# A change to a kernel

A Trainium2 kernel in raw Bass. Each change is traced through the code before it is run; then its result is given, and at the end why.

## The inputs

The reference program's inputs, by name, type and shape:

~~~text
L0_attn_x: float32 [16, 512, 128]
L0_attn_basis: float32 [128, 128]
L0_attn_q_coeffs: float32 [32, 128]
L0_attn_k_coeffs: float32 [32, 128]
L0_attn_v_coeffs: float32 [32, 128]
L0_attn_o_coeffs: float32 [32, 128]
L0_attn_decay_logit: float32 []
L0_attn_out_scale: float32 []
L0_ffn_router_w: float32 [128, 4]
L0_ffn_router_b: float32 [4]
L0_ffn_load_balancer: float32 [4]
L0_ffn_sw_w1: float32 [128, 512]
L0_ffn_sw_w3: float32 [128, 512]
L0_ffn_sw_w2: float32 [512, 128]
L0_ffn_me_eq_w: float32 [128, 128]
L0_ffn_me_eq_b: float32 [128]
L0_ffn_me_wv: float32 [128, 128]
L0_ffn_me_bv: float32 [128]
L0_ffn_me_wo: float32 [128, 128]
L0_ffn_me_bo: float32 [128]
L0_ffn_me_c1w: float32 [128, 256]
L0_ffn_me_c1b: float32 [256]
L0_ffn_me_c2w: float32 [256, 128]
L0_ffn_me_c2b: float32 [128]
L0_ffn_ce_syn_w: float32 [128, 128]
L0_ffn_ce_syn_b: float32 [128]
L0_ffn_ce_wv: float32 [128, 128]
L0_ffn_ce_bv: float32 [128]
L0_ffn_ce_wo: float32 [128, 128]
L0_ffn_ce_bo: float32 [128]
L0_ffn_ce_n1g: float32 [128]
L0_ffn_ce_n1b: float32 [128]
L0_ffn_ce_f1w: float32 [128, 256]
L0_ffn_ce_f1b: float32 [256]
L0_ffn_ce_f2w: float32 [256, 128]
L0_ffn_ce_f2b: float32 [128]
L0_ffn_ce_n2g: float32 [128]
L0_ffn_ce_n2b: float32 [128]
L0_ffn_ce_gen_w: float32 [128, 128]
L0_ffn_ce_gen_b: float32 [128]
L0_ffn_ml_w1: float32 [128, 512]
L0_ffn_ml_b1: float32 [512]
L0_ffn_ml_w2: float32 [512, 128]
L0_ffn_ml_b2: float32 [128]
~~~

## The kernel

This version passes the check below. Parts that the changes do not touch are left out, as marked.

~~~python
from contextlib import ExitStack
import concourse.bass as bass
from concourse import mybir
F32 = mybir.dt.float32
F32R = mybir.dt.float32r
I32 = mybir.dt.int32
ALU = mybir.AluOpType
ACT = mybir.ActivationFunctionType
AX = mybir.AxisListType
P = 128
GROUPS = 16
T = 512
NT = T // P
PAIRS = GROUPS // 2
C = 32
E = 4
I = 512
EPS = 1e-5
DMA_INC = 16
LOADS = [
    [("ce_x0", P + 1), ("ce_wv", P), ("ce_wo", P)],
    [("basisT", P), ("qkT", 4 * C), ("vcT", C), ("ocT", C), ("router", E)],
# ... lines 23 to 27 left out
COL, LOAD_OF, SPAN = {}, {}, []
# ... lines 29 to 31 left out
    for _name, _width in _load:
# ... lines 33 to 36 left out
WCOLS = _at
VECS = ["me_bv", "me_bo", "me_c1b0", "me_c1b1", "ce_bv", "ce_bo", "n1g", "n1b", "f1b0", "f1b1", "f2b",
        "n2g", "n2b", "ml_b10", "ml_b11", "ml_b12", "ml_b13", "ml_b2"]
ROWS = {"gen_b": (0, P), "router_b": (P, E), "balancer": (P + E, E), "decay_logit": (P + 2 * E, 1),
        "out_scale": (P + 2 * E + 1, 1), "me_c2b": (P + 2 * E + 2, P)}
RCOLS = 2 * (P + E + 1)
SPLIT, _at = {}, 0
for _name, _width in (("w1", I), ("w3", I), ("ml", I), ("f1", 2 * P), ("f2", 2 * P), ("w2", I), ("me", 2 * P), ("qk", 4 * C)):
    SPLIT[_name] = _at
    _at += _width
SCOLS = _at
WEIGHT_SPLITS = [(SPLIT["w1"], "sw_w1", 2 * I), (SPLIT["ml"], "ml_w1", I + 2 * P), (SPLIT["f2"], "f2w", 2 * P + I)]
FIRST_SPLITS = 2
EX_BANK = {3: 0, 0: 1, 2: 1, 1: 0}
LOGW = P + E
TOKW = LOGW + 2 * C
B = 32
BEHIND = NT - 1
SWAPS = P // B
ZEROTH = BEHIND * P - 1
DIAGONALS = ZEROTH + 1 + 2 * P
UNITS = ["tok0", "tok1", "tok2", "tok3", "a0", "b0", "c0", "c1", "c2", "c3", "st", "sc",
         "a1", "b1", "f1_0", "f1_1", "a2", "b2", "a3", "b3", "e3", "f2", "m0", "m1"]
NU = len(UNITS)
BANKS = 4
assert 2 * NU % BANKS == 0
class Group:
    def __init__(self, pair, off):
        self.pair, self.off = pair, off
        self.par = off % 2
    def next(self):
        return Group(self.pair, self.off + 1)
    def prev(self):
        return Group(self.pair, self.off - 1)
    def count(self, per, n):
        return self.pair * (2 * per) + (self.off * per + n)
    def half(self, per, n):
        return self.pair * per + (self.off // 2 * per + n)
    def index(self):
        return self.pair * 2 + self.off
    def bank(self, unit):
        return (NU * self.off + UNITS.index(unit)) % BANKS
    def uses_before(self, unit):
        return self.pair * (2 * NU // BANKS) + (NU * self.off + UNITS.index(unit)) // BANKS
def two_more(g):
    return not (isinstance(g.pair, int) and g.pair == PAIRS - 1)
def wait(eng, sem, value):
    if not isinstance(value, int) or value > 0:
        eng.wait_ge(sem, value)
def build(nc: bass.Bass, x: bass.AP, weights: bass.AP, vecs: bass.AP, rows: bass.AP, out: bass.AP):
    with ExitStack() as ctx:
        def sb(name, shape, dt=F32):
            return ctx.enter_context(nc.sbuf_tensor(name, shape, dt))
        def sem(name):
            return ctx.enter_context(nc.semaphore(name))
        W = sb("W", [P, WCOLS])
        VEC = sb("VEC", [P, len(VECS)])
        ROW = sb("ROW", [P, RCOLS])
        WH = sb("WH", [P, SCOLS], F32R)
        WL = sb("WL", [P, SCOLS], F32R)
        TH = sb("TH", [P, TOKW], F32R)
        TL = sb("TL", [P, TOKW], F32R)
        tokb = sb("tokb", [P, P + E])
        ident = sb("ident", [P, P])
# ... lines 101 to 103 left out
        gen_bias = sb("gen_bias", [P, P])
        earlier = sb("earlier", [P, E, E])
        minus1 = sb("minus1", [P, NT])
        eps4 = sb("eps4", [P, NT])
        nhalf = sb("nhalf", [P, NT])
        mask = sb("mask", [P, P])
        reach = sb("reach", [BEHIND * C, BEHIND * P])
        depth = sb("depth", [P, 2])
        scaled = sb("scaled", [P, I])
        table_pick = sb("table_pick", [P, 1])
        decay = sb("decay", [P, 1])
        falling = sb("falling", [1, DIAGONALS])
        X = [sb(f"X{k}", [P, NT, P]) for k in range(2)]
        OUT = [sb(f"OUT{k}", [P, NT, P]) for k in range(2)]
        xn = sb("xn", [P, NT, P])
        xb = sb("xb", [P, NT, P])
        xh = [sb(f"xh{k}", [P, T], F32R) for k in range(2)]
        xl = [sb(f"xl{k}", [P, T], F32R) for k in range(2)]
        kv = sb("kv", [P, NT, 2 * C])
        kd = sb("kd", [P, BEHIND, C])
        qd = sb("qd", [BEHIND * C, BEHIND * P])
        state = sb("state", [BEHIND * C, C])
        foundh, foundl = (sb(name, [NT * C, P], F32R) for name in ("foundh", "foundl"))
        pl = sb("pl", [P, NT, P + E])
        n1 = sb("n1", [P, NT, P])
        Q = sb("Q", [3 * C, T], F32R)
        K = sb("K", [3 * C, T], F32R)
# ... lines 131 to 161 left out
        pr = sb("pr", [P, NT, P])
        e2 = sb("e2", [P, NT, P])
        gate = sb("gate", [P, 4, T])
        S = [ctx.enter_context(nc.psum_tensor(f"S{b}", [P, T], F32)) for b in range(BANKS)]
        TR = ctx.enter_context(nc.psum_tensor("TR", [P, T], F32))
        EX = [ctx.enter_context(nc.psum_tensor(f"EX{b}", [P, NT, P], F32)) for b in range(2)]
        ATT = ctx.enter_context(nc.psum_tensor("ATT", [P, NT, P], F32))
        LAST1 = [EX[EX_BANK[0]][:, 0, :], EX[EX_BANK[3]][:, 0, :], ATT[:, 0, :], S[0][:, 0:P]]
        qk_bank = ATT[:, :, :].rearrange("p t n -> p (t n)")
        turning = [nc.dram_tensor(f"turning{n}", (P, NT, P), F32, kind="Internal").ap() for n in range(2)]
# ... lines 172 to 176 left out
        fold_high = sem("fold_high")
# ... lines 178 to 180 left out
        mask_loaded = sem("mask_loaded")
# ... lines 182 to 198 left out
        x_kept = sem("x_kept")
        e3_kept = sem("e3_kept")
        x_high = sem("x_high")
        x_split = sem("x_split")
        qk_ready = sem("qk_ready")
        qk_high = sem("qk_high")
        qk_split = sem("qk_split")
        kv_taken = sem("kv_taken")
        kd_ready = sem("kd_ready")
        qd_ready = sem("qd_ready")
        found_ready = sem("found_ready")
        found_taken = sem("found_taken")
        found_low = sem("found_low")
# ... lines 212 to 237 left out
        u_read = sem("u_read")
# ... lines 239 to 243 left out
        def w(name, first=0, width=None):
            at, full = COL[name]
            return W[:, at + first:at + first + (full if width is None else width)]
        def vec(name):
            n = VECS.index(name)
            return VEC[:, n:n + 1]
        def row(name):
            at, width = ROWS[name]
            return ROW[:, at:at + width]
        ALL = [S[0], S[1], S[2], S[3], EX[0], EX[1], ATT]
        flat = [b[:, :] if len(b.shape) == 2 else b[:, :, :].rearrange("p t n -> p (t n)") for b in ALL]
        FIRST = ["ce1", "oT", "qkv", "ce", "ce_b"]
        MM = FIRST + ["me1", "gen", "me2", "gen_b", "me", "me_b"]
        TAKEN = [name for name in MM if name not in ("ce1", "oT")]
        SETUP_EX = {"me1": 1, "gen": 0, "me2": 1, "gen_b": 0, "me": 1, "me_b": 1}
        bank_of = [n % len(ALL) if n < len(FIRST) else ALL.index(EX[SETUP_EX[MM[n]]]) for n in range(len(MM))]
        def prod(name, rows_=P, cols=P):
            if name == "me_b":
                return flat[bank_of[MM.index("me")]][:, 2 * P:2 * P + 2]
            return flat[bank_of[MM.index(name)]][0:rows_, 0:cols]
        block = ctx.enter_context(nc.Block())
        def turns(eng, turn, tail):
            turn(Group(0, 0), True, False)
            turn(Group(0, 1), False, False)
            with eng.Fori(1, PAIRS - 1) as i:
                turn(Group(i, 0), False, False)
                turn(Group(i, 1), False, False)
            turn(Group(PAIRS - 1, 0), False, False)
            turn(Group(PAIRS - 1, 1), False, True)
            tail(Group(PAIRS - 1, 1))
        @block.sync
        def _(sp):
            def load_x(g):
                sp.dma_start(X[g.par][:, :, :], x[g.index()].rearrange("(t p) h -> p t h", p=P)) \
                    .then_inc(x_loaded[g.par], DMA_INC)
            load_x(Group(0, 0))
            for n, (a, b) in enumerate(SPAN):
                sp.dma_start(W[:, a:b], weights[:, a:b]).then_inc(w_loaded[n], DMA_INC)
            load_x(Group(0, 1))
            for name in ("gen_b", "me_c2b"):
                at, width = ROWS[name]
                sp.dma_start(row(name), rows[0:1, at:at + width].broadcast_to([P, width])) \
                    .then_inc(bias_rows_loaded, DMA_INC)
            sp.wait_ge(decay_step, DECAY_STEPS)
            diagonals = falling[:, :]
            source, start = diagonals.tensor, diagonals.offset + ZEROTH
            sp.dma_start(depth[:, :], bass.AP(source, start, [diagonals.ap[0], [-1, P], [1, 2]])) \
                .then_inc(depth_loaded, DMA_INC)
            sp.dma_start(mask[:, :], bass.AP(source, start + 1, [diagonals.ap[0], [-1, P], [1, P]])) \
                .then_inc(mask_loaded, DMA_INC)
            for n in range(BEHIND):
                sp.dma_start(reach[n * C:(n + 1) * C, :], bass.AP(source, start - (P - 1) - n * P,
                                                                  [diagonals.ap[0], [0, C], [1, BEHIND * P]])) \
                    .then_inc(mask_loaded, DMA_INC)
            def swap(g, dst, src, way, kept, done):
                sp.dma_start(way, src[:, :, :]).then_inc(kept, DMA_INC)
                sp.wait_ge(kept, g.count(DMA_INC, DMA_INC))
                for j in range(SWAPS):
                    sp.dma_start(dst[j * B:(j + 1) * B, :, :].rearrange("p t (i q) -> p t i q", q=B),
                                 bass.AP(way.tensor, way.offset + j * B, [[T, B], [P, NT], [B * T, P // B], [1, B]])) \
                        .then_inc(done, DMA_INC)
            def swap_x(g):
                sp.wait_ge(x_normed, g.count(NT, NT))
                swap(g.prev(), xb, xn, turning[0], x_kept, x_swapped)
            def swap_e3(g):
                b = g.bank("e3")
                sp.wait_ge(released[b], g.uses_before("e3") + 1)
                swap(g, e3b, e3T, turning[1], e3_kept, e3_swapped)
            def store(g):
                sp.wait_ge(out_ready, g.count(1, 1))
                sp.dma_start(out[g.index()].rearrange("(t p) h -> p t h", p=P), OUT[g.par][:, :, :]) \
                    .then_inc(out_stored[g.par], DMA_INC)
            def turn(g, first, last):
                if not first:
                    swap_e3(g.prev())
                if not last:
                    swap_x(g.next())
                if two_more(g):
                    sp.wait_ge(att_added, g.count(1, 1))
                    load_x(Group(g.pair, g.off + 2))
                if not first:
                    store(g.prev())
            def last_store(g):
                half = NT // 2
                for n in range(2):
                    sp.wait_ge(last_mixed, (n + 1) * half)
                    sp.dma_start(out[g.index()].rearrange("(t p) h -> p t h", p=P)[:, n * half:(n + 1) * half, :],
                                 OUT[g.par][:, n * half:(n + 1) * half, :]).then_inc(out_stored[g.par], DMA_INC)
            turns(sp, turn, last_store)
            for k in range(2):
                sp.wait_ge(out_stored[k], DMA_INC * (PAIRS + k))
        @block.gpsimd
        def _(pool):
            steps = [0]
            def const(ins):
                steps[0] += 1
                ins.then_inc(pool_const, 1)
                pool.wait_ge(pool_const, steps[0])
# ... lines 342 to 352 left out
            def root(k):
                pool.tensor_tensor(veps[k][:, :], mv[k][:, :, 1], eps4[:, :], ALU.add)
                pool.tensor_tensor(negmean[k][:, :], mv[k][:, :, 0], minus1[:, :], ALU.mult)
                pool.drain()
                return pool.tensor_tensor(rstd[k][:, :], veps[k][:, :], nhalf[:, :], ALU.pow)
            def norm(k, src, dst, done):
                root(k)
                pool.drain()
                for t in range(NT):
                    pool.tensor_scalar(dst[:, t, :], src[:, t, 0:P], negmean[k][:, t:t + 1], rstd[k][:, t:t + 1],
                                       ALU.add, ALU.mult).then_inc(done, 1)
            def norm_x(g):
                pool.wait_ge(x_stats, g.count(1, 1))
                norm("x", X[g.par], xn, x_normed)
            pool.wait_ge(x_stats, 1)
            root("x").then_inc(first_root, 1)
            def low_weights(splits):
                for n in splits:
                    first_col, name, width = WEIGHT_SPLITS[n]
                    pool.wait_ge(split_high, n + 1)
                    src = w(name, 0, width)
                    cols = slice(first_col, first_col + width)
                    pool.tensor_tensor(WL[:, cols], src, WH[:, cols], ALU.subtract).then_inc(split_low, 1)
# ... lines 376 to 395 left out
            def root_u(g):
                pool.wait_ge(u_stats, g.count(1, 1))
                pool.tensor_tensor(veps["u"][:, :], mv["u"][:, :, 1], eps4[:, :], ALU.add)
                pool.drain()
                pool.tensor_tensor(rstd["u"][:, :], veps["u"][:, :], nhalf[:, :], ALU.pow).then_inc(u_rstd, 1)
            turns(pool, turn, root_u)
        @block.scalar
        def _(act):
            small = slice(P, P + 2 * E + 2)
            act.dma_start(ROW[:, small], rows[0:1, small].broadcast_to([P, 2 * E + 2])).then_inc(row_loaded, DMA_INC)
            act.dma_start(VEC[:, :], vecs).then_inc(vec_loaded, DMA_INC)
            act.wait_ge(row_loaded, DMA_INC)
            act.activation(table_pick[:, :], row("decay_logit"), ACT.Gelu)
            act.activation(decay[:, :], row("decay_logit"), ACT.Tanh, scale=0.5).then_inc(decay_tanh, 1)
            def take_x(g):
                act.wait_ge(x_turned, g.count(1, 1))
                act.copy(xh[g.par][:, :], TR[:, :]).then_inc(x_high, 1)
            def high_weights(n):
                first_col, name, width = WEIGHT_SPLITS[n]
                act.wait_ge(w_loaded[LOAD_OF[name]], DMA_INC)
                src = w(name, 0, width)
                act.copy(WH[:, first_col:first_col + width], src).then_inc(split_high, 1)
            act.wait_ge(vec_loaded, DMA_INC)
            act.wait_ge(w_loaded[LOAD_OF["ce_x0"]], DMA_INC)
            act.activation(bcast[:, 2, :], w("ce_x0", P, 1).broadcast_to([P, P]), ACT.Identity, bias=vec("ce_bo")) \
                .then_inc(ce_linked, 1)
            act.wait_ge(setup_mm, MM.index("ce1") + 1)
            act.copy(ce_x1[:, :], prod("ce1")).then_inc(ce_linked, 1)
            act.activation(bcast[:, 0, :], prod("ce1", cols=P + 1)[:, P:P + 1].broadcast_to([P, P]), ACT.Identity,
                           bias=vec("ce_bv")).then_inc(ce_linked, 1)
            act.wait_ge(setup_mm, MM.index("oT") + 1)
            act.mul(oT[:, :], prod("oT", C), row("out_scale")[0:C]).then_inc(setup_act, 1)
            act.copy(TH[:, P:LOGW], w("router")).then_inc(setup_act, 1)
            act.wait_ge(setup_mm, MM.index("ce") + 1)
            qkv = prod("qkv", cols=5 * C)
            at = SPLIT["qk"]
            act.copy(WH[:, at:at + 2 * C], qkv[:, 0:2 * C])
            act.copy(WH[:, at + 2 * C:at + 4 * C], qkv[:, C:3 * C])
            act.copy(TH[:, LOGW:TOKW], qkv[:, 3 * C:5 * C]).then_inc(fold_high, 1)
            act.copy(TH[:, 0:P], prod("ce")).then_inc(fold_high, 1)
            high_weights(0)
            act.wait_ge(pool_const, POOL_CONSTS)
            act.wait_ge(setup_act, 1)
            for t in range(NT):
                act.copy(back[t * C:(t + 1) * C, t * P:(t + 1) * P], oT[:, :]).then_inc(back_laid, 1)
            take_x(Group(0, 0))
            act.wait_ge(back_laid, NT)
            act.copy(backh[:, :], back[:, :]).then_inc(back_high, 1)
            high_weights(1)
            act.wait_ge(w_loaded[LOAD_OF["gen_w"]], DMA_INC)
            act.mul(gen_s[:, :], w("gen_w"), vec("n2g")).then_inc(setup_act, 1)
            act.copy(bcast[:, 1, :], vec("n2b").broadcast_to([P, P])).then_inc(setup_act, 1)
            def turn(g, first, last):
                def unit(name):
                    act.wait_ge(unit_ready, g.count(NU, UNITS.index(name) + 1))
                    return S[g.bank(name)], released[g.bank(name)]
                def half_gate(j):
                    a, _ = unit(f"a{j}")
                    act.activation(th[:, j, :], a[:, :], ACT.Tanh, scale=0.5).then_inc(th_ready, 1)
                for t in range(NT):
                    tok, _ = unit(f"tok{t}")
                    act.copy(kv[:, t, :], tok[:, LOGW:TOKW]).then_inc(kv_taken, 1)
                if first:
                    for n in range(FIRST_SPLITS, len(WEIGHT_SPLITS)):
                        high_weights(n)
                act.wait_ge(qk_ready, g.count(1, 1))
                act.copy(Q[:, :], qk_bank[0:3 * C, :]).then_inc(qk_high, 1)
                half_gate(0)
                act.copy(K[0:C, :], qk_bank[3 * C:4 * C, :])
                act.copy(K[C:2 * C, :], qk_bank[3 * C:4 * C, :]).then_inc(qk_high, 1)
                if first:
                    act.wait_ge(depth_loaded, DMA_INC)
                act.wait_ge(kv_taken, g.count(NT, NT))
                act.mul(kd[:, :, :], kv[:, 1:NT, 0:C], depth[:, 0:1]).then_inc(kd_ready, 1)
                for j in range(4):
                    c, free = unit(f"c{j}")
                    act.activation(hid[3][:, j, :], c[:, :], ACT.Gelu, bias=vec(f"ml_b1{j}")).then_inc(free, 1)
                st, free = unit("st")
                act.copy(state[:, :], st[0:BEHIND * C, 0:C]).then_inc(free, 1)
                act.wait_ge(c_turned, g.count(1, 1))
                act.activation(h2[:, :], TR[:, :], ACT.Identity, bias=vec("n1b"), scale=vec("n1g")) \
                    .then_inc(h2_ready, 1)
                act.wait_ge(h2_ready, g.count(1, 1))
                act.copy(h2h[:, :], h2[:, :]).then_inc(h2_high, 1)
                half_gate(1)
                for j in range(4):
                    act.wait_ge(released[g.bank(f"c{j}")], g.uses_before(f"c{j}") + 1)
                    act.copy(hid3h[:, j, :], hid[3][:, j, :]).then_inc(hid3_high, 1)
                act.wait_ge(found_ready, g.count(1, 1))
                act.copy(foundh[:, :], ATT[:, 0, :]).then_inc(found_taken, 1)
                if first:
                    act.wait_ge(w_loaded[LOAD_OF["sw_w2"]], DMA_INC)
                    act.mul(scaled[:, :], w("sw_w2"), 0.5).then_inc(half_done, 1)
                for j in range(2):
                    f, free = unit(f"f1_{j}")
                    act.activation(hid[2][:, j, :], f[:, :], ACT.Relu, bias=vec(f"f1b{j}")).then_inc(free, 1)
                act.wait_ge(released[g.bank("f1_1")], g.uses_before("f1_1") + 1)
                act.copy(hidh[:, :, :], hid[2][:, :, :]).then_inc(hid_high, 1)
                half_gate(2)
                act.wait_ge(lean_ready, g.count(1, 1))
# ... lines 496 to 507 left out
        def _(dve):
            chain = [0]
            def link(ins):
                chain[0] += 1
                ins.then_inc(setup_dve, 1)
                dve.wait_ge(setup_dve, chain[0])
            def x_moments(g):
                dve.wait_ge(x_loaded[g.par], g.half(DMA_INC, DMA_INC))
                for t in range(NT):
                    dve.bn_stats(stats["x"][:, t, :], X[g.par][:, t, :])
                dve.drain()
                for t in range(NT):
                    ins = dve.bn_aggr(mv["x"][:, t, :], stats["x"][:, t, :])
                ins.then_inc(x_stats, 1)
            step = [0]
            def decay_link(ins):
                step[0] += 1
                ins.then_inc(decay_step, 1)
                dve.wait_ge(decay_step, step[0])
# ... lines 527 to 541 left out
            def product(name):
                assert TAKEN[taken[0]] == name
                dve.wait_ge(setup_mm, MM.index(name) + 1)
                taken[0] += 1
            def took(ins):
                ins.then_inc(setup_took, 1)
                dve.wait_ge(setup_took, taken[0])
            dve.tensor_tensor(tokb[:, P:P + E], row("router_b"), row("balancer"), ALU.add)
            product("qkv")
            qkv, at = prod("qkv", cols=5 * C), SPLIT["qk"]
            dve.wait_ge(fold_high, 1)
            dve.tensor_tensor(WL[:, at:at + 2 * C], qkv[:, 0:2 * C], WH[:, at:at + 2 * C], ALU.subtract)
            dve.tensor_tensor(WL[:, at + 2 * C:at + 4 * C], qkv[:, C:3 * C], WH[:, at + 2 * C:at + 4 * C], ALU.subtract)
            took(dve.tensor_tensor(TL[:, LOGW:TOKW], qkv[:, 3 * C:5 * C], TH[:, LOGW:TOKW], ALU.subtract))
            product("ce")
            dve.wait_ge(fold_high, 2)
            took(dve.tensor_tensor(TL[:, 0:P], prod("ce"), TH[:, 0:P], ALU.subtract))
            dve.wait_ge(first_root, 1)
            for t in range(NT):
                dve.tensor_scalar(xn[:, t, :], X[0][:, t, :], negmean["x"][:, t:t + 1], rstd["x"][:, t:t + 1],
                                  ALU.add, ALU.mult).then_inc(x_normed, 1)
            dve.wait_ge(setup_act, 2)
            dve.tensor_tensor(TL[:, P:LOGW], w("router"), TH[:, P:LOGW], ALU.subtract)
            product("ce_b")
            took(dve.tensor_copy(tokb[:, 0:P], prod("ce_b")))
            def x_low(g):
                dve.wait_ge(x_high, g.count(1, 1))
                dve.tensor_tensor(xl[g.par][:, :], TR[:, :], xh[g.par][:, :], ALU.subtract).then_inc(x_split, 1)
            x_low(Group(0, 0))
            dve.wait_ge(back_high, 1)
            dve.tensor_tensor(backl[:, :], back[:, :], backh[:, :], ALU.subtract).then_inc(back_low, 1)
            dve.wait_ge(vec_loaded, DMA_INC)
            def found_rest(g):
                dve.wait_ge(found_taken, g.count(1, 1))
                dve.tensor_tensor(foundl[:, :], ATT[:, 0, :], foundh[:, :], ALU.subtract).then_inc(found_low, 1)
            def fold_first():
                dve.wait_ge(w_loaded[LOAD_OF["me_x0"]], DMA_INC)
                product("me1")
                dve.tensor_scalar(me_x1[:, P:P + 1], prod("me1", cols=P + 1)[:, P:P + 1], vec("me_bv"), None, ALU.add)
                took(dve.tensor_copy(me_x1[:, 0:P], prod("me1")))
                product("gen")
                took(dve.tensor_copy(gen_c[:, :], prod("gen")))
            def fold_second():
                product("me2")
                dve.tensor_scalar(me_x2[:, P:P + 1], prod("me2", cols=P + 1)[:, P:P + 1], vec("me_bo"), None, ALU.add)
                took(dve.tensor_copy(me_x2[:, 0:P], prod("me2")))
                product("gen_b")
                dve.wait_ge(bias_rows_loaded, 2 * DMA_INC)
                took(dve.tensor_tensor(gen_bias[:, :], prod("gen_b"), row("gen_b"), ALU.add))
            def fold_last():
                me = slice(SPLIT["me"], SPLIT["me"] + 2 * P)
                product("me")
                dve.wait_ge(setup_mm, len(MM))
                link(dve.tensor_copy(WH[:, me], prod("me", cols=2 * P)))
                took(dve.tensor_tensor(WL[:, me], prod("me", cols=2 * P), WH[:, me], ALU.subtract))
                product("me_b")
                took(dve.tensor_tensor(me_b[:, :], prod("me_b", cols=2),
                                       VEC[:, VECS.index("me_c1b0"):VECS.index("me_c1b0") + 2], ALU.add))
            def mix(g, e, added, count=None, src=None):
                dve.wait_ge(ex_ready[e], g.count(1, 1))
                dve.wait_ge(added, g.count(1, 1) if count is None else count)
                for t in range(NT):
                    ins = dve.scalar_tensor_tensor(out=OUT[g.par][:, t, :], in0=(src or EX[EX_BANK[e]])[:, t, :],
                                                   scalar=coef[g.par][:, t, e:e + 1], in1=OUT[g.par][:, t, :],
                                                   op0=ALU.mult, op1=ALU.add)
                ins.then_inc(ex_taken[e], 1)
            def expert2_scale(g):
                dve.wait_ge(u_rstd, g.count(1, 1))
                dve.wait_ge(ex_ready[2], g.count(1, 1))
                for t in range(NT):
                    ins = dve.scalar_tensor_tensor(out=e2[:, t, :], in0=EX[EX_BANK[2]][:, t, :],
                                                   scalar=rstd["u"][:, t:t + 1], in1=gen_bias[:, :],
                                                   op0=ALU.mult, op1=ALU.add)
                ins.then_inc(ex_taken[2], 1)
            def expert2_add(g):
                dve.wait_ge(ex_taken[2], g.count(1, 1))
                dve.wait_ge(ex_taken[3], g.count(1, 1))
                for t in range(NT):
                    ins = dve.scalar_tensor_tensor(out=OUT[g.par][:, t, :], in0=e2[:, t, :],
                                                   scalar=coef[g.par][:, t, 2:3], in1=OUT[g.par][:, t, :],
                                                   op0=ALU.mult, op1=ALU.add)
                ins.then_inc(out_ready, 1)
            def expert0(g):
                mix(g, 0, bias1_added)
            def expert1(g):
                mix(g, 1, ex_taken[0])
            def u_moments(g):
                dve.wait_ge(u_turned, g.count(1, 1))
                for t in range(NT):
                    ins = dve.bn_stats(stats["u"][:, t, :], ATT[:, t, :])
                ins.then_inc(u_read, 1)
            def u_combine(g):
                dve.drain()
                for t in range(NT):
                    ins = dve.bn_aggr(mv["u"][:, t, :], stats["u"][:, t, :])
                ins.then_inc(u_stats, 1)
            def turn_next(g):
                dve.wait_ge(route_step, g.count(ROUTE_STEPS, ROUTE_STEPS - 1))
                dve.wait_ge(h2_ready, g.count(1, 1))
                dve.wait_ge(x_swapped, g.count(SWAPS * DMA_INC, SWAPS * DMA_INC))
                dve.transpose(TR[:, :], xb[:, :, :].rearrange("p t n -> p (t n)")).then_inc(x_turned, 1)
            def turn(g, first, last):
                def unit(name):
                    dve.wait_ge(unit_ready, g.count(NU, UNITS.index(name) + 1))
                    return S[g.bank(name)], released[g.bank(name)]
                def masked_scores():
                    sc, free = unit("sc")
                    dve.tensor_tensor(pr[:, :, :], sc[:, :].rearrange("p (s t) -> p s t", s=NT),
                                      mask[:, :].unsqueeze(1).broadcast_to([P, NT, P]), ALU.mult).then_inc(free, 1)
                def silu(j):
                    dve.wait_ge(th_ready, g.count(4, j + 1))
                    a, a_free = S[g.bank(f"a{j}")], released[g.bank(f"a{j}")]
                    dve.scalar_tensor_tensor(out=gate[:, j, :], in0=th[:, j, :], scalar=1.0, in1=a[:, :],
                                             op0=ALU.add, op1=ALU.mult).then_inc(a_free, 1)
                    b, b_free = unit(f"b{j}")
                    dve.wait_ge(a_free, g.uses_before(f"a{j}") + 1)
                    dve.tensor_tensor(hid[0][:, j, :], gate[:, j, :], b[:, :], ALU.mult).then_inc(b_free, 1)
                rs = [0]
                def route(ins):
                    rs[0] += 1
                    ins.then_inc(route_step, 1)
                    dve.wait_ge(route_step, g.count(ROUTE_STEPS, rs[0]))
# ... lines 664 to 672 left out
                for t in range(NT):
                    dve.wait_ge(kv_taken, g.count(NT, t + 1))
                    dve.tensor_tensor(pl[:, t, :], S[g.bank(f"tok{t}")][:, 0:LOGW], tokb[:, :], ALU.add) \
                        .then_inc(released[g.bank(f"tok{t}")], 1)
                for t in range(NT):
                    b = g.bank(f"tok{t}")
                    dve.wait_ge(released[b], g.uses_before(f"tok{t}") + 1)
                    dve.bn_stats(stats["c"][:, t, :], pl[:, t, 0:P])
                dve.drain()
                for t in range(NT):
                    ins = dve.bn_aggr(mv["c"][:, t, :], stats["c"][:, t, :])
                ins.then_inc(c_stats, 1)
                dve.wait_ge(qk_high, g.count(2, 1))
                dve.tensor_tensor(Q[C:2 * C, :], qk_bank[C:2 * C, :], Q[C:2 * C, :], ALU.subtract)
                silu(0)
                if not first:
                    u_combine(g.prev())
                dve.wait_ge(qk_high, g.count(2, 2))
                dve.tensor_tensor(K[2 * C:3 * C, :], qk_bank[3 * C:4 * C, :], K[C:2 * C, :], ALU.subtract) \
                    .then_inc(qk_split, 1)
                if first:
                    x_moments(g.next())
                if first:
                    fold_first()
                if not first:
                    expert0(g.prev())
                if first:
                    dve.wait_ge(mask_loaded, (1 + BEHIND) * DMA_INC)
                dve.tensor_tensor(qd[:, :], qk_bank[0:BEHIND * C, 0:BEHIND * P], reach[:, :], ALU.mult) \
                    .then_inc(qd_ready, 1)
                masked_scores()
                dve.wait_ge(h2_high, g.count(1, 1))
                dve.tensor_tensor(h2l[:, :], h2[:, :], h2h[:, :], ALU.subtract).then_inc(h2_low, 1)
                if first:
                    fold_second()
# ... lines 708 to 724 left out
                dve.scalar_tensor_tensor(out=lean[:, :, :], in0=topsum.unsqueeze(2).broadcast_to([P, NT, E]),
                                         scalar=-0.5, in1=logit, op0=ALU.mult, op1=ALU.add).then_inc(lean_ready, 1)
                route(dve.tensor_scalar(half[:, :, :], rank, 1.5, 0.5, ALU.is_lt, ALU.mult))
                if not first:
# ... lines 729 to 739 left out
                if not first:
                    wait(dve, ex_taken[3], g.prev().count(1, 0))
                    dve.wait_ge(e3_swapped, g.prev().count(SWAPS * DMA_INC, SWAPS * DMA_INC))
                    dve.transpose(e3t[:, :, :].rearrange("p t n -> p (t n)"), e3b[:, :, :].rearrange("p t n -> p (t n)")) \
                        .then_inc(ex_ready[3], 1)
# ... lines 745 to 778 left out
                def zero(t):
                    dve.wait_ge(last_zero, t + 1)
                    dve.scalar_tensor_tensor(out=OUT[g.par][:, t, :], in0=S[t][:, 0:P],
                                             scalar=coef[g.par][:, t, 0:1], in1=OUT[g.par][:, t, :],
                                             op0=ALU.mult, op1=ALU.add).then_inc(last_step, 1)
# ... lines 784 to 806 left out
        def _(pe):
            done = [0]
            def setup(name, n_out, lhsT, rhs=None, rows_=P):
                assert MM[done[0]] == name
                before = [n for n in range(done[0]) if bank_of[n] == bank_of[done[0]]]
                if before:
                    after(MM[before[-1]])
                pairs = ((lhsT, rhs),) if rhs is not None else lhsT
                for n, (a, b) in enumerate(pairs):
                    ins = pe.matmul(prod(name, rows_, n_out), a, b, start=(n == 0), stop=(n == len(pairs) - 1))
                ins.then_inc(setup_mm, 1)
                done[0] += 1
            def after(name):
                pe.wait_ge(setup_took, TAKEN.index(name) + 1)
# ... lines 821 to 830 left out
            def idle_products(count, cols):
                for _ in range(count):
                    pe.matmul(ATT[:, 0, :][:, 0:cols], ident[:, :], W[:, 0:cols], start=True, stop=True)
            def turn_x(g):
                for t in range(NT):
                    pe.wait_ge(x_normed, g.count(NT, t + 1))
                    ins = pe.transpose(TR[:, t * P:(t + 1) * P], xn[:, t, :], ident[:, :])
                ins.then_inc(x_turned, 1)
# ... lines 839 to 841 left out
            def fold_first():
                pe.wait_ge(w_loaded[LOAD_OF["me_x0"]], DMA_INC)
                setup("me1", P + 1, w("me_wv"), w("me_x0"))
                pe.wait_ge(setup_act, ACT_SETUP)
                setup("gen", P, center[:, :], gen_s[:, :])
            def fold_second():
                after("me1")
                setup("me2", P + 1, w("me_wo"), me_x1[:, :])
                setup("gen_b", P, bcast[:, 1, :], w("gen_w"))
            def fold_last():
                after("me2")
                setup("me", 2 * P, me_x2[:, 0:P], w("me_c1w"))
                for j in range(2):
                    ins = pe.matmul(prod("me_b")[:, j:j + 1], w("me_c1w", j * P, P),
                                    me_x2[:, P:P + 1], start=True, stop=True)
                ins.then_inc(setup_mm, 1)
            after("ce_b")
            def expert0(g):
                wait(pe, ex_taken[2], g.count(1, 0))
                b = g.bank("b3")
                pe.wait_ge(released[b], g.uses_before("b3") + 1)
                for t in range(NT):
                    for j in range(4):
                        ins = pe.matmul(EX[EX_BANK[0]][:, t, :], hid[0][:, j, t * P:(t + 1) * P],
                                        scaled[:, j * P:(j + 1) * P], start=(j == 0), stop=(j == 3))
                ins.then_inc(ex_ready[0], 1)
            def expert3(g):
                pe.wait_ge(ex_taken[1], g.prev().count(1, 1))
                b = g.bank("e3")
                pe.wait_ge(released[b], g.uses_before("e3") + 1)
                for t in range(NT):
                    ins = pe.transpose(EX[EX_BANK[3]][:, t, :], e3T[:, t, :], ident[:, :])
                ins.then_inc(ex_ready[3], 1)
            def expert1(g):
                wait(pe, ex_taken[1], g.count(1, 0))
                b = g.bank("m1")
                pe.wait_ge(released[b], g.uses_before("m1") + 1)
                for t in range(NT):
                    for j in range(2):
                        ins = pe.matmul(EX[EX_BANK[1]][:, t, :], hid[1][:, j, t * P:(t + 1) * P],
                                        w("me_c2w", j * P, P), start=(j == 0), stop=(j == 1))
                ins.then_inc(ex_ready[1], 1)
            def expert2(g):
                pe.wait_ge(ex_taken[0], g.count(1, 1))
                for t in range(NT):
                    ins = pe.matmul(EX[EX_BANK[2]][:, t, :], u[:, t * P:(t + 1) * P], gen_c[:, :],
                                    start=True, stop=True)
                ins.then_inc(ex_ready[2], 1)
            def last_experts(g):
# ... lines 891 to 906 left out
                for t in range(NT):
                    if t == 0:
                        pe.wait_ge(ex_taken[2], g.prev().count(1, 1))
                    elif t == 1:
                        pe.wait_ge(ex_taken[3], g.count(1, 1))
                    elif t == 2:
                        pe.wait_ge(u_read, g.count(1, 1))
                    else:
                        pe.wait_ge(last_step, 2)
# ... lines 916 to 919 left out
            def turn(g, first, last):
                def fill(name):
                    wait(pe, released[g.bank(name)], g.uses_before(name))
                    return S[g.bank(name)]
                def three(name, col, hi, lo):
                    bank = fill(name)
                    wh, wl = WH[:, col:col + P], WL[:, col:col + P]
                    pe.matmul(bank[:, :], wh, hi, start=True, stop=False)
                    pe.matmul(bank[:, :], wh, lo, start=False, stop=False)
                    pe.matmul(bank[:, :], wl, hi, start=False, stop=True).then_inc(unit_ready, 1)
                h, l = xh[g.par][:, :], xl[g.par][:, :]
                def gates(j):
                    three(f"a{j}", SPLIT["w1"] + j * P, h, l)
                    three(f"b{j}", SPLIT["w3"] + j * P, h, l)
# ... lines 934 to 936 left out
                    pe.matmul(bank[:, 0:TOKW], h[:, t * P:(t + 1) * P], TH[:, :], start=True, stop=False)
                    pe.matmul(bank[:, 0:TOKW], h[:, t * P:(t + 1) * P], TL[:, :], start=False, stop=False)
                    pe.matmul(bank[:, 0:TOKW], l[:, t * P:(t + 1) * P], TH[:, :], start=False, stop=True) \
                        .then_inc(unit_ready, 1)
                if first:
                    fold_first()
                if not first:
                    pe.wait_ge(u_read, g.prev().count(1, 1))
                wh, wl = (m[:, SPLIT["qk"]:SPLIT["qk"] + 4 * C] for m in (WH, WL))
                pe.matmul(qk_bank, wh, h, start=True, stop=False)
                pe.matmul(qk_bank, wh, l, start=False, stop=False)
                pe.matmul(qk_bank, wl, h, start=False, stop=True).then_inc(qk_ready, 1)
                if first:
                    pe.wait_ge(split_low, 1)
                gates(0)
                if first:
                    pe.wait_ge(split_low, 2)
                for j in range(4):
                    three(f"c{j}", SPLIT["ml"] + j * P, h, l)
                pe.wait_ge(kd_ready, g.count(1, 1))
                bank = fill("st")
                for n in range(BEHIND):
                    ins = pe.matmul(bank[n * C:(n + 1) * C, 0:C], kd[:, n, :], kv[:, n + 1, C:2 * C],
                                    start=True, stop=True)
                ins.then_inc(unit_ready, 1)
                for t in range(NT):
                    pe.wait_ge(c_normed, g.count(NT, t + 1))
                    ins = pe.transpose(TR[:, t * P:(t + 1) * P], n1[:, t, :], ident[:, :])
                ins.then_inc(c_turned, 1)
                pe.wait_ge(qk_split, g.count(1, 1))
                bank = fill("sc")
                for s in range(NT):
                    here = slice(s * P, (s + 1) * P)
                    ins = pe.matmul(bank[:, here], K[:, here], Q[:, here], start=True, stop=True)
                ins.then_inc(unit_ready, 1)
                gates(1)
                if not first:
                    expert1(g.prev())
                if not first:
                    expert2(g.prev())
                for name in ("sc", "st"):
                    b = g.bank(name)
                    pe.wait_ge(released[b], g.uses_before(name) + 1)
                pe.wait_ge(qd_ready, g.count(1, 1))
                for t in range(NT):
                    ins = pe.matmul(ATT[t * C:(t + 1) * C, 0, :], kv[:, t, C:2 * C], pr[:, t, :],
                                    start=True, stop=(t == NT - 1))
                for t in range(BEHIND):
                    ins = pe.matmul(ATT[t * C:(t + 1) * C, 0, :], state[:, :], qd[:, t * P:(t + 1) * P],
                                    start=False, stop=True)
                ins.then_inc(found_ready, 1)
                if first:
# ... lines 989 to 998 left out
                pe.matmul(qk_bank, foundl[:, :], backh[:, :], start=False, stop=False)
                pe.matmul(qk_bank, foundh[:, :], backl[:, :], start=False, stop=True).then_inc(att_ready, 1)
                gates(2)
                gates(3)
# ... lines 1003 to 1032 left out
                b = g.bank("f2")
                pe.wait_ge(released[b], g.uses_before("f2") + 1)
                pe.wait_ge(att_added, g.count(1, 1))
                for t in range(NT):
# ... lines 1037 to 1041 left out
ROUTE_STEPS = 10
DECAY_STEPS = 10
DECAY_BEFORE_X = 8
IDLE_BEFORE = 5
IDLE_BEHIND = 3
POOL_CONSTS = 11
ACT_SETUP = 4
def kernel(**inputs):
# ... lines 1050 to 1053 left out
    def chunks(m):
        return np.concatenate([m[j * P:(j + 1) * P] for j in range(m.shape[0] // P)], axis=1)
# ... lines 1056 to 1086 left out
    args = [nc.dram_tensor(n, v.shape, mybir.dt.from_np(v.dtype), kind="ExternalInput").ap()
            for n, v in arrays.items()]
    out = nc.dram_tensor("out", (GROUPS, T, P), F32, kind="ExternalOutput").ap()
# ... lines 1090 to 1093 left out
~~~

## The check

Each version is built for the chip and then run in the instruction-level simulator with its race detector on. The run must end, and the outputs must be finite and agree with the reference within bounds. A version can fail by a data race, a semaphore race, a deadlock, NaN or inf, wrong values, a read of memory that it has not written, or a refusal by the build. The simulator fills memory that was never written with NaN and refuses most reads of bytes that still belong to an earlier tile.

## Change 1, to the kernel above

~~~diff
--- before.py
+++ after.py
@@ -41,7 +41,7 @@
         "out_scale": (P + 2 * E + 1, 1), "me_c2b": (P + 2 * E + 2, P)}
 RCOLS = 2 * (P + E + 1)
 SPLIT, _at = {}, 0
-for _name, _width in (("w1", I), ("w3", I), ("ml", I), ("f1", 2 * P), ("f2", 2 * P), ("w2", I), ("me", 2 * P), ("qk", 4 * C)):
+for _name, _width in (("w1", I), ("w3", I), ("ml", I), ("f1", 2 * P), ("f2", 2 * P), ("w2", I), ("me", 2 * P)):
     SPLIT[_name] = _at
     _at += _width
 SCOLS = _at
@@ -49,7 +49,7 @@
 FIRST_SPLITS = 2
 EX_BANK = {3: 0, 0: 1, 2: 1, 1: 0}
 LOGW = P + E
-TOKW = LOGW + 2 * C
+TOKW = LOGW + 3 * C
 B = 32
 BEHIND = NT - 1
 SWAPS = P // B
@@ -107,7 +107,8 @@
         eps4 = sb("eps4", [P, NT])
         nhalf = sb("nhalf", [P, NT])
         mask = sb("mask", [P, P])
-        reach = sb("reach", [BEHIND * C, BEHIND * P])
+        reach = sb("reach", [2 * C, BEHIND * P])
+        reach_far = sb("reach_far", [C, BEHIND * P])
         depth = sb("depth", [P, 2])
         scaled = sb("scaled", [P, I])
         table_pick = sb("table_pick", [P, 1])
@@ -119,7 +120,7 @@
         xb = sb("xb", [P, NT, P])
         xh = [sb(f"xh{k}", [P, T], F32R) for k in range(2)]
         xl = [sb(f"xl{k}", [P, T], F32R) for k in range(2)]
-        kv = sb("kv", [P, NT, 2 * C])
+        kv = sb("kv", [P, NT, 3, 2, C])
         kd = sb("kd", [P, BEHIND, C])
         qd = sb("qd", [BEHIND * C, BEHIND * P])
         state = sb("state", [BEHIND * C, C])
@@ -202,6 +203,7 @@
         x_split = sem("x_split")
         qk_ready = sem("qk_ready")
         qk_high = sem("qk_high")
+        q_again = sem("q_again")
         qk_split = sem("qk_split")
         kv_taken = sem("kv_taken")
         kd_ready = sem("kd_ready")
@@ -292,8 +294,9 @@
             sp.dma_start(mask[:, :], bass.AP(source, start + 1, [diagonals.ap[0], [-1, P], [1, P]])) \
                 .then_inc(mask_loaded, DMA_INC)
             for n in range(BEHIND):
-                sp.dma_start(reach[n * C:(n + 1) * C, :], bass.AP(source, start - (P - 1) - n * P,
-                                                                  [diagonals.ap[0], [0, C], [1, BEHIND * P]])) \
+                to = reach[n * C:(n + 1) * C, :] if n < 2 else reach_far[:, :]
+                sp.dma_start(to, bass.AP(source, start - (P - 1) - n * P,
+                                          [diagonals.ap[0], [0, C], [1, BEHIND * P]])) \
                     .then_inc(mask_loaded, DMA_INC)
             def swap(g, dst, src, way, kept, done):
                 sp.dma_start(way, src[:, :, :]).then_inc(kept, DMA_INC)
@@ -428,10 +431,8 @@
             act.copy(TH[:, P:LOGW], w("router")).then_inc(setup_act, 1)
             act.wait_ge(setup_mm, MM.index("ce") + 1)
             qkv = prod("qkv", cols=5 * C)
-            at = SPLIT["qk"]
-            act.copy(WH[:, at:at + 2 * C], qkv[:, 0:2 * C])
-            act.copy(WH[:, at + 2 * C:at + 4 * C], qkv[:, C:3 * C])
-            act.copy(TH[:, LOGW:TOKW], qkv[:, 3 * C:5 * C]).then_inc(fold_high, 1)
+            act.copy(TH[:, LOGW:LOGW + 2 * C], qkv[:, C:3 * C])
+            act.copy(TH[:, LOGW + 2 * C:TOKW], qkv[:, 4 * C:5 * C]).then_inc(fold_high, 1)
             act.copy(TH[:, 0:P], prod("ce")).then_inc(fold_high, 1)
             high_weights(0)
             act.wait_ge(pool_const, POOL_CONSTS)
@@ -454,19 +455,20 @@
                     act.activation(th[:, j, :], a[:, :], ACT.Tanh, scale=0.5).then_inc(th_ready, 1)
                 for t in range(NT):
                     tok, _ = unit(f"tok{t}")
-                    act.copy(kv[:, t, :], tok[:, LOGW:TOKW]).then_inc(kv_taken, 1)
+                    both = tok[:, LOGW:TOKW].rearrange("p (a c) -> p a c", a=3).unsqueeze(2).broadcast_to([P, 3, 2, C])
+                    act.copy(kv[:, t, :, :, :], both).then_inc(kv_taken, 1)
                 if first:
                     for n in range(FIRST_SPLITS, len(WEIGHT_SPLITS)):
                         high_weights(n)
+                half_gate(0)
                 act.wait_ge(qk_ready, g.count(1, 1))
-                act.copy(Q[:, :], qk_bank[0:3 * C, :]).then_inc(qk_high, 1)
-                half_gate(0)
-                act.copy(K[0:C, :], qk_bank[3 * C:4 * C, :])
-                act.copy(K[C:2 * C, :], qk_bank[3 * C:4 * C, :]).then_inc(qk_high, 1)
+                act.copy(Q[0:2 * C, :], qk_bank[0:2 * C, :]).then_inc(qk_high, 1)
+                act.copy(K[0:2 * C, :], qk_bank[2 * C:4 * C, :]).then_inc(qk_high, 1)
+                act.copy(Q[2 * C:3 * C, :], qk_bank[0:C, :]).then_inc(q_again, 1)
                 if first:
                     act.wait_ge(depth_loaded, DMA_INC)
                 act.wait_ge(kv_taken, g.count(NT, NT))
-                act.mul(kd[:, :, :], kv[:, 1:NT, 0:C], depth[:, 0:1]).then_inc(kd_ready, 1)
+                act.mul(kd[:, :, :], kv[:, 1:NT, 1, 0, :], depth[:, 0:1]).then_inc(kd_ready, 1)
                 for j in range(4):
                     c, free = unit(f"c{j}")
                     act.activation(hid[3][:, j, :], c[:, :], ACT.Gelu, bias=vec(f"ml_b1{j}")).then_inc(free, 1)
@@ -548,11 +550,11 @@
                 dve.wait_ge(setup_took, taken[0])
             dve.tensor_tensor(tokb[:, P:P + E], row("router_b"), row("balancer"), ALU.add)
             product("qkv")
-            qkv, at = prod("qkv", cols=5 * C), SPLIT["qk"]
+            qkv = prod("qkv", cols=5 * C)
             dve.wait_ge(fold_high, 1)
-            dve.tensor_tensor(WL[:, at:at + 2 * C], qkv[:, 0:2 * C], WH[:, at:at + 2 * C], ALU.subtract)
-            dve.tensor_tensor(WL[:, at + 2 * C:at + 4 * C], qkv[:, C:3 * C], WH[:, at + 2 * C:at + 4 * C], ALU.subtract)
-            took(dve.tensor_tensor(TL[:, LOGW:TOKW], qkv[:, 3 * C:5 * C], TH[:, LOGW:TOKW], ALU.subtract))
+            dve.tensor_tensor(TL[:, LOGW:LOGW + 2 * C], qkv[:, C:3 * C], TH[:, LOGW:LOGW + 2 * C], ALU.subtract)
+            took(dve.tensor_tensor(TL[:, LOGW + 2 * C:TOKW], qkv[:, 4 * C:5 * C], TH[:, LOGW + 2 * C:TOKW],
+                                   ALU.subtract))
             product("ce")
             dve.wait_ge(fold_high, 2)
             took(dve.tensor_tensor(TL[:, 0:P], prod("ce"), TH[:, 0:P], ALU.subtract))
@@ -682,9 +684,9 @@
                 for t in range(NT):
                     ins = dve.bn_aggr(mv["c"][:, t, :], stats["c"][:, t, :])
                 ins.then_inc(c_stats, 1)
+                silu(0)
                 dve.wait_ge(qk_high, g.count(2, 1))
                 dve.tensor_tensor(Q[C:2 * C, :], qk_bank[C:2 * C, :], Q[C:2 * C, :], ALU.subtract)
-                silu(0)
                 if not first:
                     u_combine(g.prev())
                 dve.wait_ge(qk_high, g.count(2, 2))
@@ -698,7 +700,9 @@
                     expert0(g.prev())
                 if first:
                     dve.wait_ge(mask_loaded, (1 + BEHIND) * DMA_INC)
-                dve.tensor_tensor(qd[:, :], qk_bank[0:BEHIND * C, 0:BEHIND * P], reach[:, :], ALU.mult) \
+                dve.tensor_tensor(qd[0:2 * C, :], qk_bank[0:2 * C, 0:BEHIND * P], reach[:, :], ALU.mult)
+                dve.wait_ge(q_again, g.count(1, 1))
+                dve.tensor_tensor(qd[2 * C:3 * C, :], qk_bank[0:C, 0:BEHIND * P], reach_far[:, :], ALU.mult) \
                     .then_inc(qd_ready, 1)
                 masked_scores()
                 dve.wait_ge(h2_high, g.count(1, 1))
@@ -940,15 +944,16 @@
                         .then_inc(unit_ready, 1)
                 if first:
                     fold_first()
-                if not first:
-                    pe.wait_ge(u_read, g.prev().count(1, 1))
-                wh, wl = (m[:, SPLIT["qk"]:SPLIT["qk"] + 4 * C] for m in (WH, WL))
-                pe.matmul(qk_bank, wh, h, start=True, stop=False)
-                pe.matmul(qk_bank, wh, l, start=False, stop=False)
-                pe.matmul(qk_bank, wl, h, start=False, stop=True).then_inc(qk_ready, 1)
                 if first:
                     pe.wait_ge(split_low, 1)
                 gates(0)
+                if not first:
+                    pe.wait_ge(u_read, g.prev().count(1, 1))
+                for t in range(NT):
+                    pe.wait_ge(kv_taken, g.count(NT, t + 1))
+                    ins = pe.transpose(qk_bank[:, t * P:(t + 1) * P],
+                                       kv[:, t, 0:2, :, :].rearrange("p a b c -> p (a b c)"), ident[:, :])
+                ins.then_inc(qk_ready, 1)
                 if first:
                     pe.wait_ge(split_low, 2)
                 for j in range(4):
@@ -956,7 +961,7 @@
                 pe.wait_ge(kd_ready, g.count(1, 1))
                 bank = fill("st")
                 for n in range(BEHIND):
-                    ins = pe.matmul(bank[n * C:(n + 1) * C, 0:C], kd[:, n, :], kv[:, n + 1, C:2 * C],
+                    ins = pe.matmul(bank[n * C:(n + 1) * C, 0:C], kd[:, n, :], kv[:, n + 1, 2, 0, :],
                                     start=True, stop=True)
                 ins.then_inc(unit_ready, 1)
                 for t in range(NT):
@@ -964,6 +969,7 @@
                     ins = pe.transpose(TR[:, t * P:(t + 1) * P], n1[:, t, :], ident[:, :])
                 ins.then_inc(c_turned, 1)
                 pe.wait_ge(qk_split, g.count(1, 1))
+                pe.wait_ge(q_again, g.count(1, 1))
                 bank = fill("sc")
                 for s in range(NT):
                     here = slice(s * P, (s + 1) * P)
@@ -979,7 +985,7 @@
                     pe.wait_ge(released[b], g.uses_before(name) + 1)
                 pe.wait_ge(qd_ready, g.count(1, 1))
                 for t in range(NT):
-                    ins = pe.matmul(ATT[t * C:(t + 1) * C, 0, :], kv[:, t, C:2 * C], pr[:, t, :],
+                    ins = pe.matmul(ATT[t * C:(t + 1) * C, 0, :], kv[:, t, 2, 0, :], pr[:, t, :],
                                     start=True, stop=(t == NT - 1))
                 for t in range(BEHIND):
                     ins = pe.matmul(ATT[t * C:(t + 1) * C, 0, :], state[:, :], qd[:, t * P:(t + 1) * P],
~~~

### Trace

1. The hunks, in order.
- `SPLIT` loses `qk`: WH and WL shrink by 128 columns.
- `TOKW` grows from 196 to 228: TH, TL and the token product.
- `reach` becomes [64, 384]; `reach_far` [32, 384] is new.
- `kv` becomes [P, 4, 3, 2, 32].
- Semaphore `q_again` is new.
- The reach DMAs get a new destination for n = 2.
- ACT setup: the WH copies go, and TH takes two copies.
- ACT turn: broadcast copy into kv, `half_gate(0)` first, three Q/K copies, new kd source.
- DVE setup: two TL subtractions.
- DVE turn: `silu(0)` moves before the Q subtraction, and qd is split in two with a wait between.
- PE: the qk matmuls become four transposes after `gates(0)`; `sc` waits on `q_again`; kv indices change.

2. Which column blocks feed what? The old WH took blocks 0,1 and then 1,2 of the 5C product. Its result served as three Q copies and one K, while blocks 3,4 served as k and v. So the blocks are q,q,k,k,v. The new TH takes `qkv[:, C:3C]` = q,k and `qkv[:, 4C:5C]` = v. Width is 64 + 32 = 96 = TOKW - LOGW, so every column is written. TL subtracts the same pairs, and one `took` keeps the count. The first TH copy has no increment; the second carries `fold_high`. The Trainium skill gives ACT and DVE strict FIFO queues, and each later marked instruction is on the same queue with the same kind of operand, so the mark covers the earlier one.

3. Does anything printed still name the lost columns? `SPLIT["qk"]` occurred in ACT setup, DVE setup and the PE turn, and all three are removed. `qk` was last, so no other offset moves. `me` ends at the new SCOLS.

4. Token product: `bank[:, 0:TOKW]` is 228 fp32, within one bank of 512. The ACT copy reads `tok[:, 132:228]` as [P,3,1,32], broadcast to [P,3,2,32], and writes a contiguous slice. That is one partition dim and three free dims on each side, which fits the 4-D layout. `kv[:, t]` holds q,q,k,k,v,v. All 192 elements are written before `kv_taken`.

5. Transpose: `kv[:, t, 0:2, :, :]` has steps 64, 32, 1 and merges into 128 contiguous columns. Input and PSUM output are fp32, as with `xn`. Row blocks of `qk_bank` become q,q,k,k. PE waits `kv_taken >= 4*group + t + 1`. For t = 0..3 of the first group that is 1..4; for the last group, 61..64. ACT increments in that order.

6. Values: Q[0:2C] = q,q high; Q[C:2C] becomes q low; Q[2C:3C] is q high from `qk_bank[0:C]`. K[0:2C] = k,k high, and K[2C:3C] = block 3 minus K[C:2C] = k low. The product is qh·kh + ql·kh + qh·kl, as before. `kd` uses index 1 (k), and the state and ATT products use index 2 (v). qd rows 0:64 use q,q with reach rows 0 and 1, and rows 64:96 use q with `reach_far`, loaded from the n = 2 offset. `mask_loaded` still reaches 64.

7. Can the reorder deadlock? For offset 0, tok0..3 occupy banks 0..3, a0 bank 0, b0 bank 1, c0 bank 2, c1 bank 3, c2 bank 0 and c3 bank 1. a0 and b0 need tok0 and tok1 released, by DVE after `kv_taken`. ACT then does `half_gate(0)`, and DVE `silu(0)` releases a0 and b0 without any qk value. PE transposes, ACT copies on `qk_ready`, and DVE continues on `qk_high`. c2 needs only `silu(0)`. st needs `kd_ready`, which ACT issues before its c loop. In the first turn `split_low >= 1` comes from weights split in the setup. No cycle appears.

8. Could PE's moved `u_read` wait be blocked by DVE? `u_moments` is called in lines left out. The old DVE wait on `qk_high` also depended on `u_read`, so the call precedes that wait. The only instructions newly before it are `silu(0)`, which needs `gates(0)`, and PE now does those before waiting. Closed.

9. Does the earlier `silu(0)` overwrite hid[0] too soon? The printed call site for PE `expert0` is missing. Old and new `silu(0)` both require b0 of the new group. The only PE work formerly before b0 and now after it is the qk product, which does not read hid[0]. The protection carries over.

10. Overwrites: kv of g+1 is written after tok of g+1, which PE issues after every kv read of g; MATMULs complete in program order. Q of g+1 follows `qk_ready` of g+1, after `sc` of g. ATT is rewritten by the found products only after `q_again` (through the `sc` wait) and `qd_ready`. So no ACT read meets a PE write.

11. Does the shared bank collide between ACT and DVE? The Q subtraction reads quadrant 1 while ACT may read quadrants 2,3. The K subtraction reads quadrant 3 while ACT may read quadrant 0. Both are disjoint. But `qd[0:2C]` reads quadrants 0,1 with `q_again` waited only on the next line. ACT's last copy also reads quadrant 0, and `qk_high` of 2 precedes that copy. No semaphore orders these two reads.

12. How serious is that? The Trainium skill says ACT and DVE reads of one bank and quadrant collide when simultaneous, even read with read. Both paths start at the K copy's completion. ACT's copy of 512 columns from PSUM is (172 + 512)/1.2 = 570 ns. DVE first does the K subtraction over 512 columns, about (120 + 512)/0.96 = 658 ns, plus its semaphore wait. Then comes `expert0` in later turns, or moments and folds in the first. So the reads are expected to be apart, though not formally ordered. Neither writes, so no value depends on the order.

13. New operands: DVE inputs are one PSUM and one SBUF, so the two-PSUM-input rule is not touched. Partition starts 0, 32, 64 and 96 are used with 32 or 64 partitions. kv grows 2048 bytes, `reach_far` 1536, TH and TL 256, and WH and WL shrink 1024: net 2816 bytes; the total cannot be formed.

14. The riskiest new access is `qd[0:2C]` against ACT's third Q copy. It is a read-read pair separated by time rather than by a semaphore, and would fail as a race if the detector demands an order for reads of one bank. All value, write-order and progress questions close, the Q one at `pe.wait_ge(q_again, g.count(1, 1))`. The forecast leans to a pass, with a race as the alternative.

Verdict before the run: it passes the check (chance of passing: 57 in 100).

### Result

The version failed with a data race.

~~~text
PsumBankConflict: PSUM bank conflict (core 0): DVE READ(ATT) and the earlier Activation READ(ATT) both use PSUM bank 7, partitions 0-31, and nothing orders them: the earlier instruction is Activation instruction #31 and engine DVE is only synchronized with Activation instructions through #30.
Prior Instruction I-536 : ACT TensorCopy out=[dt.float32r@Q_set+32768:[[512, 32], [1, 512]]] in=[dt.float32@ATT_set:[[512, 32], [1, 512]]]  update:S[q_again]++1
Current Instruction I-1119 : DVE TensorTensor wait:S[mask_loaded]>=64 out=[dt.float32@qd_set:[[384, 64], [1, 384]]] in=[dt.float32@ATT_set:[[512, 64], [1, 384]], dt.float32@reach_set:[[384, 64], [1, 384]]] op=AluOpType.mult 
~~~

## Trying a fix

Step 11 found this fault. Activation instruction #31 is the third Q copy, which increments `q_again`; DVE is synchronized only through #30, the K copy. The lower `qd` product reads partitions 0-31 too, so its wait on `q_again` has to come before it. No other printed ATT read pair overlaps this way.

~~~diff
--- before.py
+++ after.py
@@ -701,6 +701,6 @@
                 if first:
                     dve.wait_ge(mask_loaded, (1 + BEHIND) * DMA_INC)
+                dve.wait_ge(q_again, g.count(1, 1))
                 dve.tensor_tensor(qd[0:2 * C, :], qk_bank[0:2 * C, 0:BEHIND * P], reach[:, :], ALU.mult)
-                dve.wait_ge(q_again, g.count(1, 1))
                 dve.tensor_tensor(qd[2 * C:3 * C, :], qk_bank[0:C, 0:BEHIND * P], reach_far[:, :], ALU.mult) \
                     .then_inc(qd_ready, 1)
~~~

Both `qd` products now follow ACT's last read of `qk_bank`. The earlier DVE subtractions use quadrants 1 and 3 while the copies that may overlap them use other quadrants. ACT needs nothing from DVE between the K copy and the third Q copy, so the moved wait adds no cycle, and no count or space total changes. The risk left is a second fault that the stopped run hid, in a later turn or in left-out lines; it is small. Chance of passing: 87 in 100.

The patched version passed the check.

The run confirms that one wait on `q_again` above both `qd` products satisfies the check; the patched version was not run on a chip. The patch cures the fault. It gives up only the freedom of the lower product's quadrant 1 rows to start during ACT's third Q copy. Issuing that copy before the K copy, so that the second `qk_high` also covers it, is another place to mend; no run tested it.

## Why change 1 failed

The Trainium skill's PSUM page decides the case: two engines may not access one bank and quadrant at the same time, two reads included.

In the original kernel the second `qk_high` followed every ACT read of the qk product, and DVE had waited for it before multiplying.

On a chip an overlap would raise error 1004 and return mostly wrong data. Whether the reads would overlap there is not settled.

The trace in hindsight. Step 11 found the exact pair and wrote "No semaphore orders these two reads." Step 12 then excused it: "the reads are expected to be apart, though not formally ordered", using 570 ns against 658 ns. Estimated durations are not an ordering, and the check runs with its race detector on.

Step 12's "Neither writes, so no value depends on the order" leaves out the hazard. The PSUM page says that colliding reads mostly return wrong data, and step 12 had itself cited read against read.

Step 14 closed the Q question at `pe.wait_ge(q_again, g.count(1, 1))`, which orders PE, and left the DVE reader to a doubt about the detector. The printed order of the DVE lines showed the fault before the run.

To carry over. When a change splits, adds or moves a PSUM access on one engine, check that semaphores order it, before or after, against every access, read or write, that another engine makes to the same bank and quadrant. The wait may count the increment of the earlier access or of a later instruction that completes after it. Do not replace a missing wait with estimated durations.
